# A change to a kernel

A Trainium2 kernel in raw Bass. Each change is traced through the code before it is run; then its result is given, and at the end why.

## The inputs

From the reference program:

~~~python
kernel_name = 'mk_seq_postln_d1_jaxref_r4_0086e5'
~~~

The reference program's inputs, by name, type and shape:

~~~text
L0_attn_q: float32 [1, 4096, 256]
L0_attn_in_proj_weight: float32 [768, 256]
L0_attn_in_proj_bias: float32 [768]
L0_attn_out_w: float32 [256, 256]
L0_attn_out_b: float32 [256]
L0_attn_rel_pe: float32 [129, 16]
L0_ffn_wqkv: float32 [2, 256, 1536]
L0_ffn_q_scale: float32 [2, 64]
L0_ffn_k_scale: float32 [2, 64]
L0_ffn_wo: float32 [2, 512, 256]
L0_ffn_ln_g: float32 [2, 256]
L0_ffn_ln_b: float32 [2, 256]
L0_ffn_w1: float32 [2, 256, 1364]
L0_ffn_b1: float32 [2, 1364]
L0_ffn_w2: float32 [2, 682, 256]
L0_ffn_b2: float32 [2, 256]
~~~

## The kernel

This version passes the check below. Parts that the changes do not touch are left out, as marked.

~~~python
from contextlib import ExitStack
import concourse.bass as bass
from concourse import mybir
F32 = mybir.dt.float32
BF16 = mybir.dt.bfloat16
F32R = mybir.dt.float32r
ACT = mybir.ActivationFunctionType
ALU = mybir.AluOpType
AX = mybir.AxisListType
P = 128
N = 4096
E = 256
KE = E // P
TILES = N // P
LN_EPS = 1e-5
HEADS = 16
D = E // HEADS
CLIP = 64
GROUP = P // D
CH = 512
CHUNKS = N // CH
TPC = CH // P
# ... lines 23 to 28 left out
VW = D + 1
WIN_TILES = TILES + TPC - 1
SLAB = 2 * P
# ... lines 32 to 35 left out
BLOCK_W = BLOCK_U - 1 + P
UG = BLOCK_U // 2
def project_heads(nc, x_T, w_in_T, b_in, pe_edges, q_parts, k_parts, v_wide):
    with ExitStack() as ctx:
        sb = lambda name, shape, dt=F32: ctx.enter_context(nc.sbuf_tensor(name, shape, dt))
        sem = lambda name: ctx.enter_context(nc.semaphore(name))
        weights = sb("in_weights", [P, KE, 3 * E])
        v_bias = sb("v_bias", [1, E])
        ones_row = sb("ones_row", [1, P])
        qk_bias = sb("qk_bias", [P, 4])
        edges = sb("edges", [P, 2])
        bias = sb("unit_bias", [P, 6])
        x_in = sb("x_in", [P, 2, KE, CH])
# ... lines 49 to 54 left out
        consts_in = sem("consts_in")
        x_loaded = [sem(f"x_loaded{i}") for i in range(2)]
        ones_set = sem("ones_set")
# ... lines 58 to 133 left out
        def _(act):
# ... lines 135 to 150 left out
            for n in range(CHUNKS):
# ... lines 152 to 157 left out
                for half in range(2):
                    ins = act.activation(v_stage[:, :, n * TPC + 2 * half:n * TPC + 2 * half + 2, 0:D],
# ... lines 160 to 163 left out
        def _(dve):
# ... lines 165 to 168 left out
            for unit in range(2):
                for side in range(2):
                    ins = dve.tensor_tensor(bias[:, 2 + 2 * unit + side:3 + 2 * unit + side],
                                            qk_bias[:, 2 + unit:3 + unit], edges[:, 1 - side:2 - side],
                                            ALU.add)
            ins.then_inc(bias_made, 1)
# ... lines 175 to 183 left out
            def take_low(n, v):
                at = n * 6 + v
                dve.wait_ge(mid_done, at + 1)
                dve.tensor_tensor(part[:, n % 2, 2, v, :], rest[:, v % 2, :], part[:, n % 2, 1, v, :], ALU.subtract
                                  ).then_inc(low_done, 1)
            for n in range(CHUNKS):
                for v in range(6):
                    take_rest(n, v)
# ... lines 192 to 198 stand in the diff
    SLOT_SCORES = ((0, 1), (2, 3), (), ())
    ORDER = (5, 6, 7, 8, 0, 9, 1, 10, 2, 11, 3, 4, 12, 13, 14, 15, 16, 17, 18, 19, 20, 31,
# ... lines 201 to 207 left out
    with ExitStack() as ctx:
        sb = lambda name, shape, dt=F32: ctx.enter_context(nc.sbuf_tensor(name, shape, dt))
        ps = lambda name, shape, dt=F32: ctx.enter_context(nc.psum_tensor(name, shape, dt))
        sem = lambda name: ctx.enter_context(nc.semaphore(name))
# ... lines 212 to 214 left out
        values = [sb(f"values{i}", [P, TILES, VW]) for i in range(2)]
# ... lines 216 to 220 left out
        probs = [sb(f"probs{i}", [P, 2, CH]) for i in range(4)]
# ... lines 222 to 224 left out
        L_COLS = 3 * P - 1 - 3 * PAD
        ext = sb("table_ext", [D, R_COLS + L_COLS])
# ... lines 227 to 233 stand in the diff
        out_sum = sb("out_sum", [P, TPC, VW])
        group_max = [sb(f"group_max{i}", [P, MAX_GROUPS]) for i in range(2)]
        row_max = sb("row_max", [P, TPC])
        max_parts = sb("max_parts", [P, TPC, MROWS], BF16)
        out_copy = sb("out_copy", [P, CH])
        inv_sum = sb("inv_sum", [P, TPC, 1])
        scores = [ps(f"scores{i}", [P, 2, CH]) for i in range(2)]
        out_ps = ps("out_ps", [P, CH])
        shared_ps = [ps(f"shared_ps{i}", [P, CH]) for i in range(3)]
        max_uses = [("max", i) for i in range(MAX_GROUPS)]
        SHARED_USES = (max_uses[:4] + [("bias", 0)] + max_uses[4:8] + [("bias", 1)]
# ... lines 245 to 250 stand in the diff
        cleared = sem("cleared")
        ident_ready = sem("ident_ready")
        PIECES = ((0, 8, 5), (8, 16, 7), (16, 24, 12), (24, WIN_TILES, 15))
        keys_in = [[sem(f"keys_in{i}_{j}") for j in range(4)] for i in range(2)]
# ... lines 255 to 276 left out
        normed = sem("normed")
# ... lines 278 to 281 left out
        def _(sp):
            sp.dma_start(table_raw[:], rel_T).then_inc(consts_in, 16)
            sp.dma_start(ident_f[:], ident).then_inc(consts_in, 16)
            def load_keys(n, par, j):
                h, c = place(n)
                a, b, _ = PIECES[j]
                row = 0
                for run in K_RUNS:
                    rows = run * D
# ... lines 291 to 306 left out
            def load_values(n, par):
                h, c = place(n)
                sp.dma_start(values[par][:], v_wide[bass.ds(h, 1), :, bass.ds(c * (TPC * VW), TILES * VW)]
                             ).then_inc(values_in[par], 16)
            for par in range(2):
                load_queries(par, par)
                load_max_queries(par, par)
# ... lines 314 to 319 stand in the diff
                for which in range(run):
# ... lines 321 to 323 left out
            with sp.Fori(0, TOTAL // 2 - 1) as m:
                for par in range(2):
# ... lines 326 to 328 left out
                    for j in range(4):
                        sp.wait_ge(scores_ready, n * PAIRS + PIECES[j][2] + 1)
                        load_keys(n + 2, par, j)
# ... lines 332 to 337 stand in the diff
                pool.memset(near_window[i][:], 0.0).then_inc(cleared, 1)
                pool.memset(near_bias[:, i, 0, :], 0.0).then_inc(cleared, 1)
                pool.memset(near_bias[:, i, TILES + 1, :], 0.0).then_inc(cleared, 1)
# ... lines 341 to 708 left out
def layernorm_params(dve, pool, stats, mean, rstd, scratch, expo, step, first):
    tiles = stats.shape[1]
    if dve is not None:
        a, b = stats[:, :, 1], stats[:, :, 4]
        dve.tensor_tensor(mean, a, b, ALU.add).then_inc(step, 1)
        dve.tensor_tensor(scratch, a, b, ALU.subtract).then_inc(step, 1)
        dve.wait_ge(step, first + 2)
        dve.tensor_scalar(mean, mean, 0.5, None, ALU.mult).then_inc(step, 1)
        dve.tensor_tensor(scratch, scratch, scratch, ALU.mult).then_inc(step, 1)
        dve.tensor_tensor(rstd, stats[:, :, 2], stats[:, :, 5], ALU.add).then_inc(step, 1)
        dve.wait_ge(step, first + 5)
        dve.tensor_scalar(scratch, scratch, 0.25, LN_EPS, ALU.mult, ALU.add).then_inc(step, 1)
        dve.wait_ge(step, first + 6)
        dve.scalar_tensor_tensor(out=rstd, in0=rstd, scalar=1.0 / E, in1=scratch, op0=ALU.mult,
                                 op1=ALU.add).then_inc(step, 1)
    if pool is not None:
        pool.wait_ge(step, first + 7)
        pool.tensor_tensor(rstd, rstd, expo[:, 0:tiles], ALU.pow).then_inc(step, 1)
    return first + 8
def layernorm_params(dve, pool, stats, mean, rstd, scratch, expo, step, first):
    tiles = stats.shape[1]
    if dve is not None:
        a, b = stats[:, :, 1], stats[:, :, 4]
        dve.tensor_tensor(mean, a, b, ALU.add).then_inc(step, 1)
        dve.tensor_tensor(scratch, a, b, ALU.subtract).then_inc(step, 1)
        dve.wait_ge(step, first + 2)
        dve.tensor_scalar(mean, mean, 0.5, None, ALU.mult).then_inc(step, 1)
        dve.tensor_tensor(scratch, scratch, scratch, ALU.mult).then_inc(step, 1)
        dve.tensor_tensor(rstd, stats[:, :, 2], stats[:, :, 5], ALU.add).then_inc(step, 1)
        dve.wait_ge(step, first + 5)
        dve.tensor_scalar(scratch, scratch, 0.25, LN_EPS, ALU.mult, ALU.add).then_inc(step, 1)
        dve.wait_ge(step, first + 6)
        dve.scalar_tensor_tensor(out=rstd, in0=rstd, scalar=1.0 / E, in1=scratch, op0=ALU.mult,
                                 op1=ALU.add).then_inc(step, 1)
    if pool is not None:
# ... lines 744 to 848 stand in the diff
INNER = LHEADS * LD
KI = INNER // P
HID = 682
HT = -(-HID // P)
HTAIL = HID - (HT - 1) * P
FULL = (HT - 1) * P
GATE_AT = 64
W1_COLS = 2 * FULL + GATE_AT + HTAIL
RING = 4
BATCH = 4
# ... lines 859 to 885 stand in the diff
        v_kept = [sb(f"v_kept{i}", [P, INNER]) for i in range(RING)]
        k_T = [sb(f"k_T{i}", [P, KI, P]) for i in range(2)]
# ... lines 888 to 890 left out
        turn = sb("turn", [P, 4 * LD])
        top = sb("top", [P, LHEADS])
        shift = sb("shift", [P, LHEADS])
        total = sb("total", [P, LHEADS, 1])
        inv_total = sb("inv_total", [P, LHEADS, 1])
        with ExitStack() as turn_ctx:
            win = lambda name, shape: turn_ctx.enter_context(nc.sbuf_tensor(name, shape, F32))
            tile_in = [win(f"win_tile{i}", [P, E]) for i in range(2)]
# ... lines 899 to 913 left out
        hidden = sb("hidden", [P, HT, CH])
        end_sum = sb("end_sum", [P, BATCH, E])
        end_stats = sb("end_stats", [P, BATCH, 6])
        end_mean, end_rstd, end_scratch = (sb(f"end_{n}", [P, BATCH]) for n in ("mean", "rstd", "scratch"))
        stats = sb("layer_stats", [P, BATCH, 6])
# ... lines 919 to 931 stand in the diff
                 "half_ready half_T_ready carried half_T_kept half_back h_left h_right h_stats step h_normed "
                 "h_T_ready h_T_kept h_scaled h_low w1_rounded w1_split up_ready gate_ready hidden_ready down_ready batch_done "
                 "past_cleared bias_added first_in end_added end_counted end_step end_normed stored").split()
        S = type("Semaphores", (), {n: sem("l_" + n) for n in names})
        from_one = (S.batch_done, S.down_ready, S.exp_done, S.h_T_kept, S.h_T_ready, S.h_right, S.half_back,
# ... lines 937 to 942 left out
        LAYER = TILES
# ... lines 944 to 968 left out
        @block.sync
# ... lines 970 to 990 stand in the diff
                    sp.dma_start(stage[:, :, dst:dst + cols],
                                 w_1[one, :, col:col + cols].rearrange("a (k p) n -> p (a k) n", p=P)
                                 ).then_inc(staged_in, 16)
                sp.dma_start(w2[:, 0:HT - 1, :], w_2[one, 0:full].rearrange("a (k p) n -> p (a k) n", p=P)
# ... lines 995 to 1004 left out
                sp.dma_start(b2[:], b_2[one].partition_broadcast(P)).then_inc(ffn_w_in, 16)
                sp.dma_start(gb[:], ln_gb[one].rearrange("a g (k p) -> p (a g) k", p=P),
                             allow_slow_non_contiguous=True).then_inc(ffn_w_in, 16)
                if l < DEPTH - 1:
                    sp.wait_ge(S.w1_split, l + 1)
# ... lines 1010 to 1016 stand in the diff
                sp.dma_start(out.rearrange("(t p) e -> p t e", p=P)[:, i * BATCH:(i + 1) * BATCH, :],
                             end_sum[:]).then_inc(S.stored, 16)
# ... lines 1019 to 1038 stand in the diff
                               ).then_inc(tables_in, 16)
            def rotate(g, par):
                pool.wait_ge(S.norm_guard, g + 2)
                pool.tensor_tensor(norm[par][:], norm[par][:],
                                   expo[:, 0:2 * LHEADS].rearrange("p (h a) -> p h a", a=1),
                                   ALU.pow).then_inc(S.norm_ready, 1)
                pool.wait_ge(S.turned_b, g * 2 + 2)
# ... lines 1046 to 1051 left out
            def take_half(b, g):
                pool.wait_ge(S.half_T_ready, g + 1)
                same(pool, half_in[:], tokens[:, bass.ds(b * BATCH, BATCH), P:E], one).then_inc(S.half_ready, 1)
                pool.wait_ge(S.h_T_ready, g * 2 + 1)
                same(pool, h_tok[:, :, 0:P], tokens[:, bass.ds(b * BATCH, BATCH), 0:P], one).then_inc(S.h_left, 1)
# ... lines 1057 to 1060 left out
            def batch(b, g, par, more, past):
                if more:
                    take_half(b + 1, g + 1)
                if past is not None and not (isinstance(past, int) and past < 0):
                    end_power(past)
# ... lines 1066 to 1072 stand in the diff
                take_half(0, l * BATCHES)
                batches(pool, l, batch)
            end_power(BATCHES - 1)
        @block.tensor
        def _(pe):
            def turn_tile(g, par):
                pe.wait_ge(S.tile_ready, g + 1)
                pe.wait_ge(S.v_taken, g + 1)
                for k in range(KE):
                    mm = pe.transpose(v_ps[:, k * P:(k + 1) * P], tile_in[par][:, k * P:(k + 1) * P], ident_f[:])
                mm.then_inc(S.hT_ready, 1)
            def project(g, par):
                pe.wait_ge(S.hT_kept, g + 1)
                pe.wait_ge(S.hT_low, g + 1)
# ... lines 1087 to 1185 left out
            def up(g, par, i):
                tail = i == HT - 1
                rows = GATE_AT + HTAIL if tail else P
# ... lines 1189 to 1199 left out
            def go_down(g, more):
                pe.wait_ge(S.batch_done, g + 1)
                for w in range(BATCH):
                    res = down[w // 2][:, (w % 2) * E:(w % 2 + 1) * E]
                    for i in range(HT):
                        rows = P if i < HT - 1 else HTAIL
# ... lines 1206 to 1212 left out
            def batch(b, g, par, more, past):
                for i in range(HT):
                    up(g, par, i)
                    if more and i == 0:
                        turn_half(g + 1)
# ... lines 1218 to 1229 stand in the diff
                pe.wait_ge(S.win_done, l * LAYER + LAYER + 1)
                pe.wait_ge(ffn_w_in, l * FFN_DMAS + FFN_DMAS)
# ... lines 1232 to 1237 left out
                pe.wait_ge(S.batch_done, l * BATCHES + BATCHES + 1)
        @block.scalar
        def _(act):
            def keep_hT(g, par):
                act.wait_ge(S.hT_ready, g + 3)
                act.activation(hT_a[0][par][:], v_ps[:, 0:P], ACT.Copy)
                act.activation(hT_b[0][1 - par][:, 0:1], v_ps[:, 2 * P - 1:2 * P], ACT.Copy)
                act.activation(hT_b[0][par][:, 1:P + 1], v_ps[:, P:2 * P], ACT.Copy).then_inc(S.hT_kept, 1)
# ... lines 1246 to 1260 left out
            def exps(g, par):
# ... lines 1262 to 1264 left out
                for h in range(LHEADS):
                    head = slot(h)
                    ins = act.activation(prob[:, h, :], sim[:, h, :], ACT.Exp, bias=shift[:, head:head + 1],
                                         scale=norm[par][:, head, :], accum_out=total[:, h, :])
                    if h % 4 == 3:
                        ins.then_inc(S.exp_done, 1)
            def keep_o(g):
                act.wait_ge(S.o_T_ready, g + 1)
# ... lines 1273 to 1279 stand in the diff
            def window(w, g, at, before, more):
# ... lines 1281 to 1290 left out
                act.activation(prob_T[:, 0:LHEADS, :].rearrange("p (a b) n -> p a (b n)", a=2), quad[:, 0:2, :],
                               ACT.Copy).then_inc(S.prob_T_act, 1)
# ... lines 1293 to 1304 left out
            def keep_h(g, par, k):
                act.wait_ge(S.h_T_ready, g * 2 + k + 2)
                act.activation(h_hi[par][:, k, :], bank[1 - k][:], ACT.Identity, scale=gb[:, 0, k:k + 1],
                               bias=gb[:, 1, k:k + 1]).then_inc(S.h_T_kept, 1)
            def batch(b, g, par, more, past):
                for i in range(HT):
                    rows = P if i < HT - 1 else HTAIL
# ... lines 1312 to 1314 left out
                    act.activation(gate[0:rows, i % 2, :], gate_ps, ACT.Gelu,
                                   bias=b1[0:rows, 1, i:i + 1]).then_inc(S.gate_ready, 1)
                    if more and i == 0:
                        keep_half(g + 1)
                for k in range(KE):
                    if more:
                        keep_h(g + 1, 1 - par, k)
            act.wait_ge(set_up, SET_UP)
# ... lines 1323 to 1330 stand in the diff
                take_v(l * LAYER, 0)
                keep_qk(l * LAYER, 0)
# ... lines 1333 to 1341 left out
        def _(dve):
            dve.memset(squares[:], 0.0).then_inc(set_up, 1)
            dve.sem_inc(S.hT_ready, 2)
            dve.sem_inc(S.hidden_ready, 2)
            def keep_low(g, par):
                dve.wait_ge(S.hT_kept, g + 1)
# ... lines 1348 to 1391 left out
            def divide_o(g):
                dve.wait_ge(S.pv_ready, g + 1)
                dve.wait_ge(S.total_inv, g + 2)
                for half in range(2):
                    heads = slice(4 * half, 4 * half + 4)
                    ins = dve.tensor_tensor(o_tok[:, heads, :].rearrange("p (a b) d -> p b a d", b=2),
# ... lines 1398 to 1400 left out
                                            .to_broadcast([P, 2, 2, LD]), ALU.mult)
                ins.then_inc(S.o_ready, 1)
            def add_o(w, g):
                dve.wait_ge(S.wo_ready, g + 1)
# ... lines 1405 to 1413 stand in the diff
                                  ).then_inc(S.w1_split, 1)
            def keep_h_low(g, par):
                dve.wait_ge(S.h_low, g * 2 + 1)
                for k in range(KE):
                    dve.wait_ge(S.h_T_kept, g * 2 + k + 2)
                    dve.tensor_scalar(h_exact[:, k, :], bank[1 - k][:], gb[:, 0, k:k + 1], gb[:, 1, k:k + 1],
                                      ALU.mult, ALU.add).then_inc(S.h_scaled, 1)
                for k in range(KE):
                    dve.wait_ge(S.h_scaled, g * 2 + k + 1)
                    dve.tensor_tensor(h_lo[par][:, k, :], h_exact[:, k, :], h_hi[par][:, k, :].bitcast(F32),
                                      ALU.subtract).then_inc(S.h_low, 1)
            def window(w, g, at, before, more):
# ... lines 1426 to 1430 left out
                for h in range(LHEADS):
# ... lines 1432 to 1434 left out
                    ins = dve.tensor_tensor_reduce(sim[:, h, :], quad[:, h // 2, (h % 2) * SLAB:(h % 2 + 1) * SLAB],
                                                   mask[:, which, :], 1.0, LOWEST, ALU.add, ALU.max,
                                                   top[:, slot(h):slot(h) + 1])
                ins.then_inc(S.top_ready, 1)
                dve.wait_ge(S.top_ready, g + 1)
                dve.scalar_tensor_tensor(out=shift[:], in0=top[:], scalar=-1.0, in1=norm[par][:, 0:LHEADS, 0],
                                         op0=ALU.mult, op1=ALU.mult).then_inc(S.shift_ready, 1)
# ... lines 1442 to 1452 left out
                dve.reciprocal(inv_total[:], total[:]).then_inc(S.total_inv, 1)
# ... lines 1454 to 1459 stand in the diff
                    split_w1(g // LAYER)
# ... lines 1461 to 1463 left out
            def count_batch(g):
                dve.wait_ge(S.half_back, g + 2)
                dve.wait_ge(S.h_left, g + 1)
                dve.tensor_copy(h_tok[:, :, P:E], bank[0][:].rearrange("p (b n) -> p b n", n=P)).then_inc(S.h_right, 1)
                dve.wait_ge(S.h_right, g + 2)
                for i in range(BATCH):
                    ins = dve.bn_stats(stats[:, i, :], h_tok[:, i, :])
                ins.then_inc(S.h_stats, 1)
                dve.wait_ge(S.h_stats, g + 1)
                layernorm_params(dve, None, stats, mean[:], rstd[:], scratch[:], expo, S.step, g * 8)
            def norm_batch(g):
                dve.wait_ge(S.step, g * 8 + 8)
                for i in range(BATCH):
                    ins = dve.tensor_scalar(h_tok[:, i, :], h_tok[:, i, :], mean[:, i:i + 1], rstd[:, i:i + 1],
# ... lines 1478 to 1486 left out
            def end_count(b):
                dve.wait_ge(S.end_added, b + 1)
                for i in range(BATCH):
                    ins = dve.bn_stats(end_stats[:, i, :], end_sum[:, i, :])
# ... lines 1491 to 1495 left out
            def end_norm(b):
                dve.wait_ge(S.end_step, b * 8 + 8)
                for i in range(BATCH):
                    ins = dve.tensor_scalar(end_sum[:, i, :], end_sum[:, i, :], end_mean[:, i:i + 1], end_rstd[:, i:i + 1],
                                            ALU.subtract, ALU.mult)
                ins.then_inc(S.end_normed, 1)
            def batch(b, g, par, more, past):
# ... lines 1503 to 1505 left out
                for i in range(HT):
                    rows = P if i < HT - 1 else HTAIL
# ... lines 1508 to 1510 left out
                    dve.scalar_tensor_tensor(out=hidden[0:rows, i, :], in0=quad[0:rows, 2 * (i % 2), :],
                                             scalar=b1[0:rows, 0, i:i + 1], in1=gate[0:rows, i % 2, :],
                                             op0=ALU.add, op1=ALU.mult).then_inc(S.hidden_ready, 1)
# ... lines 1514 to 1522 left out
                dve.tensor_tensor(whole, whole, b2[:].to_broadcast([P, BATCH, E]), ALU.add).then_inc(S.bias_added, 1)
# ... lines 1524 to 1527 left out
                for j in range(2):
# ... lines 1529 to 1538 stand in the diff
                dve.wait_ge(attn_w_in, l * 32 + 32)
                keep_low(l * LAYER, 0)
                scale_table(0, l * LAYER)
                sum_squares(l * LAYER, 0)
                scale_rotate(l * LAYER)
# ... lines 1544 to 1553 left out
def build(nc, ins, out):
    q_parts = nc.dram_tensor("q_parts", [HEADS, 3 * D, N], BF16, kind="Internal").ap()
    k_parts = nc.dram_tensor("k_parts", [HEADS, 3 * D, 2 * N], BF16, kind="Internal").ap()
    v_wide = nc.dram_tensor("v_wide", [HEADS, P, 2 * TILES * VW], F32, kind="Internal").ap()
# ... lines 1558 to 1571 stand in the diff
    half = np.arange(0, LD, 2, dtype=f)
    inv_freq = f(1.0) / np.power(f(10000.0), half / f(LD), dtype=f)
    t = np.arange(N, dtype=f)
    freqs = t[:, None] * inv_freq[None, :]
    base = (half + f(0.4 * LD)) / f(1.4 * LD)
    power = (t - f(N // 2)) / f(P // 2)
    scale = np.power(base[None, :], power[:, None], dtype=f)
    cos, sin = np.cos(freqs), np.sin(freqs)
    both = lambda a, b: np.concatenate([a, b], axis=1)
    rotary = np.concatenate([both(cos * scale, cos * scale), both(cos / scale, cos / scale),
# ... lines 1582 to 1584 left out
    masks = np.stack([hidden | (j < 0), hidden]) * f(-3e37)
# ... lines 1586 to 1606 left out
    ins, feed = {}, {}
# ... lines 1608 to 1610 left out
        ins[name] = nc.dram_tensor(f"in_{name}", a.shape, mybir.dt.from_np(a.dtype), kind="ExternalInput").ap()
# ... lines 1612 to 1615 left out
~~~

## The check

Each version is built for the chip and then run in the instruction-level simulator with its race detector on. The run must end, and the outputs must be finite and agree with the reference within bounds. A version can fail by a data race, a semaphore race, a deadlock, NaN or inf, wrong values, a read of memory that it has not written, or a refusal by the build. The simulator fills memory that was never written with NaN and refuses most reads of bytes that still belong to an earlier tile. The race detector takes semaphore waits and drains, with what follows from them, as order. Queue order serves between TensorE's matmuls and transposes, except in the row-tile case below; on another engine it does not order a compute instruction's write after an earlier compute instruction's read, whatever the distance. It also counts as data races, when nothing orders them, two engines on one PSUM bank and 32-partition quadrant, reads included; two matmuls from different row tiles of one tiling mode into one bank and quadrant; and two Pool instructions in which different Q7 cores both read or both write the same 16 partitions, the cores being counted from each operand's start partition. A wait on an engine's compute instruction covers its earlier compute instructions. Most reads of SBUF or PSUM bytes last written under another tensor's name are refused, padding included.

## Change 1, to the kernel above

~~~diff
--- before.py
+++ after.py
@@ -192,7 +192,7 @@
                     take_low(n, v)
 def same(pool, out, in_, ones):
     return pool.tensor_tensor(out, in_, ones[:].to_broadcast(list(in_.shape)), ALU.mult)
-def attend(nc, q_parts, k_parts, v_wide, rel_T, ident, attn):
+def attend(nc, q_parts, k_parts, v_wide, rel_T, ident, w_out_T, b_out, ident_f, out_weights, out_bias, attn):
     NEXT_GEN = CHUNKS + 1
     LEAD = 16
     TOTAL = HEADS * CHUNKS
@@ -227,7 +227,6 @@
         ext_rest = sb("table_rest", [D, R_COLS + L_COLS])
         ext_part = sb("table_part", [D, 3, R_COLS + L_COLS], BF16)
         ext_rows = sb("table_rows", [ROWS, R_COLS + L_COLS], BF16)
-        ident_f = sb("ident_f", [P, P])
         ident_b = sb("ident_b", [P, P], BF16)
         one_f = sb("one_f", [P, 1, 1])
         one_b = sb("one_b", [ROWS, 1], BF16)
@@ -245,6 +244,7 @@
                        + max_uses[8:ROWS_SLOT] + [("rows", 0)] + max_uses[ROWS_SLOT:] + [("sum", 0)])
         shared = lambda *use: shared_ps[SHARED_USES.index(use) % 3][:]
         consts_in = sem("consts_in2")
+        out_in = sem("out_in")
         table_cut = sem("table_cut")
         table_rows_in = sem("table_rows_in")
         table_ready = sem("table_ready")
@@ -314,6 +314,8 @@
                 for j in range(4):
                     load_keys(par, par, j)
                 load_values(par, par)
+            sp.dma_start(out_weights[:], w_out_T.rearrange("(k p) n -> p k n", p=P)).then_inc(out_in, 16)
+            sp.dma_start(out_bias[:], b_out.rearrange("(a n) -> a n", a=1).partition_broadcast(P)).then_inc(out_in, 16)
             sp.wait_ge(table_cut, 3)
             row = 0
             for run in K_RUNS:
@@ -332,6 +334,7 @@
                     load_queries(n + 2, par)
                     sp.wait_ge(pv_done, n * QUADS + QUADS + 2)
                     load_values(n + 2, par)
+            sp.wait_ge(out_in, 32)
         @block.gpsimd
         def _(pool):
             for i in range(2):
@@ -744,105 +747,145 @@
         pool.wait_ge(step, first + 7)
         pool.tensor_tensor(rstd, rstd, expo[:, 0:tiles], ALU.pow).then_inc(step, 1)
     return first + 8
-def join_heads(nc, x, w_out_T, b_out, ident, tokens, first_norm, first_stored):
+def join_heads(nc, x, rotary, masks, w_qkv, qk_rows, w_o, weights, bias, ident_f, early, tokens, first_norm):
+    PIECE = 4
+    PIECES = TILES // PIECE
+    AHEAD = 2
+    GROUPS = ((0, 8), (8, 16), (16, 24), (24, 28), (28, TILES))
+    GROUP_OF = [g for g, (a, b) in enumerate(GROUPS) for _ in range(a, b)]
+    NORM_AFTER = {13 + i: (i,) for i in range(8)}
+    NORM_AFTER.update({23 + i: (8 + 2 * i, 9 + 2 * i) for i in range(4)})
+    NORM_AFTER.update({29 + i: (16 + i,) for i in range(3)})
     with ExitStack() as ctx:
         sb = lambda name, shape, dt=F32: ctx.enter_context(nc.sbuf_tensor(name, shape, dt))
         sem = lambda name: ctx.enter_context(nc.semaphore(name))
-        weights = sb("out_weights", [P, KE, E])
-        bias = sb("out_bias", [1, E])
-        ones_row = sb("join_ones", [1, P])
-        ident_f = sb("join_ident", [P, P])
-        tile_in = sb("join_tile", [P, 2, E])
-        tile_T = sb("join_tile_T", [P, 2, E])
+        tile_T = [sb(f"join_tile_T{i}", [P, E]) for i in range(4)]
         x_rows = sb("x_rows", [P, TILES, E])
         stats = sb("join_stats", [P, TILES, 6])
-        mean, rstd, scratch, expo = (sb(f"join_{n}", [P, TILES]) for n in ("mean", "rstd", "scratch", "expo"))
-        turned = [ctx.enter_context(nc.psum_tensor(f"join_turned{i}", [P, CH], F32)) for i in range(2)]
-        joined = [ctx.enter_context(nc.psum_tensor(f"join_joined{i}", [P, CH], F32)) for i in range(2)]
-        consts_in = sem("join_consts")
-        ones_set = sem("join_ones_set")
-        x_in = sem("join_x_in")
-        picked = sem("picked")
+        mean, rstd, scratch, shift, expo = (sb(f"join_{n}", [P, TILES])
+                                            for n in ("mean", "rstd", "scratch", "shift", "expo"))
+        turned = [ctx.enter_context(nc.psum_tensor(f"join_turned{i}", [P, CH], F32)) for i in range(4)]
+        joined = [ctx.enter_context(nc.psum_tensor(f"join_joined{i}", [P, CH], F32)) for i in range(4)]
+        x_in = [sem(f"join_x_in{i}") for i in range(PIECES)]
+        expo_set = sem("join_expo_set")
+        x_biased = sem("join_x_biased")
         tile_turned = sem("tile_turned")
         tile_kept = sem("tile_kept")
         tile_joined = sem("tile_joined")
         summed = sem("summed")
         counted = sem("counted")
         step = sem("join_step")
+        mean_turned = sem("join_mean_turned")
+        group_ready = sem("join_group_ready")
         normed = sem("join_normed")
         block = ctx.enter_context(nc.Block())
         @block.sync
         def _(sp):
-            sp.dma_start(weights[:], w_out_T.rearrange("(k p) n -> p k n", p=P)).then_inc(consts_in, 16)
-            sp.dma_start(bias[:], b_out.rearrange("(a n) -> a n", a=1)).then_inc(consts_in, 16)
-            sp.dma_start(ident_f[:], ident).then_inc(consts_in, 16)
-            sp.dma_start(x_rows[:], x.rearrange("(t p) e -> p t e", p=P)).then_inc(x_in, 16)
-            sp.wait_ge(normed, TILES)
-            sp.dma_start(first_norm, tokens[:]).then_inc(first_stored, 16)
+            rows = x.rearrange("(t p) e -> p t e", p=P)
+            for i in range(PIECES):
+                sp.dma_start(x_rows[:, i * PIECE:(i + 1) * PIECE, :], rows[:, i * PIECE:(i + 1) * PIECE, :]
+                             ).then_inc(x_in[i], 16)
+            sp.dma_start(early.w_stage[:].rearrange("p (k n) -> p k n", k=KE),
+                         w_qkv[0:1].rearrange("a (k p) n -> p (a k) n", p=P)).then_inc(early.staged_in, 16)
+            sp.dma_start(early.mask[:], masks.rearrange("m p n -> p m n")).then_inc(early.fixed_in, 16)
+            sp.dma_start(early.rot[:, 0:RING, :], rotary.rearrange("(t p) n -> p t n", p=P)[:, 0:RING, :]
+                         ).then_inc(early.fixed_in, 16)
+            sp.dma_start(early.wo[:], w_o[0:1].rearrange("a (k p) n -> p (a k) n", p=P)
+                         ).then_inc(early.attn_w_in, 16)
+            sp.dma_start(early.qk_row[:], qk_rows[0:1].partition_broadcast(P)).then_inc(early.attn_w_in, 16)
+            for a, b in GROUPS:
+                sp.wait_ge(normed, b)
+                sp.dma_start(first_norm[:, a:b, :], tokens[:, a:b, :]).then_inc(early.first_stored, 16)
         @block.gpsimd
         def _(pool):
-            pool.memset(expo[:], -0.5).then_inc(ones_set, 1)
-            pool.sem_inc(tile_turned, 2)
-            with pool.Fori(0, TILES // 2) as m:
-                for par in range(2):
-                    t = m * 2 + par
-                    pool.wait_ge(tile_turned, t + 1)
-                    pool.tensor_copy(tile_in[:, par, :], tokens[:, bass.ds(t, 1), :]).then_inc(picked, 1)
-            pool.wait_ge(ones_set, 2)
-            layernorm_params(None, pool, stats, mean[:], rstd[:], scratch[:], expo, step, 0)
+            pool.memset(expo[:], -0.5).then_inc(expo_set, 1)
+            pool.wait_ge(expo_set, 1)
+            def add_bias(i):
+                pool.wait_ge(x_in[i], 16)
+                piece = x_rows[:, i * PIECE:(i + 1) * PIECE, :]
+                pool.tensor_tensor(piece, piece, bias[:].to_broadcast([P, PIECE, E]), ALU.add).then_inc(x_biased, 1)
+            def power(g):
+                a, b = GROUPS[g]
+                layernorm_params(None, pool, stats[:, a:b, :], mean[:, a:b], rstd[:, a:b], scratch[:, a:b], expo,
+                                 step, g * 8)
+                pool.wait_ge(step, g * 8 + 8)
+                pool.wait_ge(mean_turned, g + 1)
+                pool.tensor_tensor(shift[:, a:b], shift[:, a:b], rstd[:, a:b], ALU.mult).then_inc(group_ready, 1)
+            for i in range(PIECES):
+                add_bias(i)
+            for g in range(len(GROUPS)):
+                power(g)
         @block.tensor
         def _(pe):
-            pe.wait_ge(consts_in, 48)
-            pe.wait_ge(ones_set, 2)
-            with pe.Fori(0, TILES // 2) as m:
-                for par in range(2):
-                    t = m * 2 + par
-                    pe.wait_ge(picked, t + 1)
-                    pe.wait_ge(tile_kept, t + 1)
-                    for k in range(KE):
-                        mm = pe.transpose(turned[par][:, k * P:(k + 1) * P],
-                                          tile_in[:, par, k * P:(k + 1) * P], ident_f[:])
-                    mm.then_inc(tile_turned, 1)
-                    pe.wait_ge(tile_kept, t + 3)
-                    pe.wait_ge(summed, t + 1)
-                    for k in range(KE):
-                        pe.matmul(joined[par][:, 0:E], tile_T[:, par, k * P:(k + 1) * P],
-                                  weights[:, k, :], start=k == 0, stop=False)
-                    pe.matmul(joined[par][:, 0:E], ones_row[:], bias[:], start=False, stop=True
-                              ).then_inc(tile_joined, 1)
+            def turn(t):
+                if t >= 4:
+                    pe.wait_ge(tile_kept, t - 3)
+                for k in range(KE):
+                    mm = pe.transpose(turned[t % 4][:, k * P:(k + 1) * P], tokens[:, t, k * P:(k + 1) * P], ident_f[:])
+                mm.then_inc(tile_turned, 1)
+            def join(t):
+                pe.wait_ge(tile_kept, t + 1)
+                if t >= 4:
+                    pe.wait_ge(summed, t - 3)
+                for k in range(KE):
+                    mm = pe.matmul(joined[t % 4][:, 0:E], tile_T[t % 4][:, k * P:(k + 1) * P], weights[:, k, :],
+                                   start=k == 0, stop=k == KE - 1)
+                mm.then_inc(tile_joined, 1)
+            for t in range(AHEAD):
+                turn(t)
+            for t in range(TILES):
+                if t + AHEAD < TILES:
+                    turn(t + AHEAD)
+                join(t)
         @block.scalar
         def _(act):
             act.preload_act_table(ACT.Exp)
-            act.sem_inc(tile_kept, 2)
-            with act.Fori(0, TILES // 2) as m:
-                for par in range(2):
-                    t = m * 2 + par
-                    act.wait_ge(tile_turned, t + 3)
-                    act.wait_ge(summed, t + 1)
-                    act.activation(tile_T[:, par, :], turned[par][:, 0:E], ACT.Copy).then_inc(tile_kept, 1)
+            def keep(t):
+                act.wait_ge(tile_turned, t + 1)
+                if t >= 4:
+                    act.wait_ge(tile_joined, t - 3)
+                act.activation(tile_T[t % 4][:], turned[t % 4][:, 0:E], ACT.Copy).then_inc(tile_kept, 1)
+            def normalise(t):
+                act.wait_ge(group_ready, GROUP_OF[t] + 1)
+                act.activation(tokens[:, t, :], tokens[:, t, :], ACT.Identity, scale=rstd[:, t:t + 1],
+                               bias=shift[:, t:t + 1]).then_inc(normed, 1)
+            for t in range(TILES):
+                keep(t)
+                for past in NORM_AFTER.get(t, ()):
+                    normalise(past)
+            act.wait_ge(early.staged_in, 16)
+            act.activation(early.wqkv_hi[:].rearrange("p k n -> p (k n)"), early.w_stage[:], ACT.Copy
+                           ).then_inc(early.w_rounded, 1)
+            for t in range(1 + max(max(past) for past in NORM_AFTER.values()), TILES):
+                normalise(t)
         @block.vector
         def _(dve):
-            dve.memset(ones_row[:], 1.0).then_inc(ones_set, 1)
-            dve.sem_inc(summed, 2)
-            dve.wait_ge(x_in, 16)
-            with dve.Fori(0, TILES // 2) as m:
-                for par in range(2):
-                    t = m * 2 + par
-                    dve.wait_ge(tile_joined, t + 1)
-                    tile = tokens[:, bass.ds(t, 1), :]
-                    dve.tensor_tensor(tile, joined[par][:, 0:E], x_rows[:, bass.ds(t, 1), :], ALU.add
-                                      ).then_inc(summed, 1)
-                    dve.wait_ge(summed, t + 3)
-                    dve.bn_stats(stats[:, bass.ds(t, 1), :], tile).then_inc(counted, 1)
-            dve.wait_ge(counted, TILES)
-            end = layernorm_params(dve, None, stats, mean[:], rstd[:], scratch[:], expo, step, 0)
-            dve.wait_ge(step, end)
-            normalise(dve, tokens, mean, rstd, normed)
-def normalise(dve, tokens, mean, rstd, normed):
-    with dve.Fori(0, TILES) as t:
-        tile = tokens[:, bass.ds(t, 1), :]
-        dve.tensor_scalar(tile, tile, mean[:, bass.ds(t, 1)], rstd[:, bass.ds(t, 1)],
-                          ALU.subtract, ALU.mult).then_inc(normed, 1)
+            def add(t):
+                dve.wait_ge(tile_joined, t + 1)
+                if t % PIECE == 0:
+                    dve.wait_ge(x_biased, t // PIECE + 1)
+                dve.tensor_tensor(tokens[:, t, :], joined[t % 4][:, 0:E], x_rows[:, t, :], ALU.add
+                                  ).then_inc(summed, 1)
+            def count(t):
+                dve.wait_ge(summed, t + 1)
+                dve.bn_stats(stats[:, t, :], tokens[:, t, :]).then_inc(counted, 1)
+                g = GROUP_OF[t]
+                a, b = GROUPS[g]
+                if t == b - 1:
+                    dve.wait_ge(counted, b)
+                    layernorm_params(dve, None, stats[:, a:b, :], mean[:, a:b], rstd[:, a:b], scratch[:, a:b], expo,
+                                     step, g * 8)
+                    dve.wait_ge(step, g * 8 + 7)
+                    dve.tensor_scalar(shift[:, a:b], mean[:, a:b], -1.0, None, ALU.mult).then_inc(mean_turned, 1)
+            for t in range(TILES):
+                add(t)
+                if t > 0:
+                    count(t - 1)
+            count(TILES - 1)
+            dve.wait_ge(early.w_rounded, 1)
+            dve.tensor_tensor(early.wqkv_lo[:].rearrange("p k n -> p (k n)"), early.w_stage[:],
+                              early.wqkv_hi[:].rearrange("p k n -> p (k n)").bitcast(F32), ALU.subtract
+                              ).then_inc(early.w_split, 1)
 DEPTH = 2
 LHEADS = 8
 LD = 64
@@ -859,27 +902,22 @@
 BATCHES = TILES // BATCH
 QK_SCALE = 8.0
 LOWEST = -3.3e38
-def local_layers(nc, w_qkv, qk_rows, w_o, ln_gb, w_1, b_1, w_2, b_2, rotary, masks, ident, tokens, first_norm,
-                 first_stored, out):
+FIRST_STORED = 5 * 16
+def local_layers(nc, w_qkv, qk_rows, w_o, ln_gb, w_1, b_1, w_2, b_2, rotary, ident_f, early, tokens, first_norm, out):
     with ExitStack() as ctx:
         sb = lambda name, shape, dt=F32: ctx.enter_context(nc.sbuf_tensor(name, shape, dt))
         sem = lambda name: ctx.enter_context(nc.semaphore(name))
         bank = [ctx.enter_context(nc.psum_tensor(f"bank{i}", [P, CH], F32)) for i in range(4, 8)]
         quad = ctx.enter_context(nc.psum_tensor("quad", [P, 4, CH], F32))
-        wqkv_hi = sb("wqkv_hi", [P, KE, 3 * INNER], F32R)
-        wqkv_lo = sb("wqkv_lo", [P, KE, 3 * INNER], F32R)
-        wo = sb("wo", [P, KI, E])
         w1_hi = sb("w1_hi", [P, KE, W1_COLS], F32R)
         w1_lo = sb("w1_lo", [P, KE, W1_COLS], F32R)
         w2 = sb("w2", [P, HT, E])
         b2 = sb("b2", [P, 1, E])
         b1 = sb("b1", [P, 2, HT])
         gb = sb("ln_gb", [P, 2, KE])
-        qk_row = sb("qk_row", [P, 4 * LD])
-        rot = sb("rot", [P, TILES, 4 * LD])
-        mask = sb("mask", [P, 2, SLAB])
-        ident_f = sb("layer_ident", [P, P])
-        w_stage = sb("w_stage", [P, KE * 3 * INNER])
+        wqkv_hi, wqkv_lo, w_stage, wo, qk_row, rot, mask = (
+            early.wqkv_hi, early.wqkv_lo, early.w_stage, early.wo, early.qk_row, early.rot, early.mask)
+        fixed_in, staged_in, attn_w_in = early.fixed_in, early.staged_in, early.attn_w_in
         flat = lambda t: t[:].rearrange("p k n -> p (k n)")
         hT_a = [[sb(f"hT_a_{n}{i}", [P, P], F32R) for i in range(2)] for n in ("hi", "lo")]
         hT_b = [[sb(f"hT_b_{n}{i}", [P, P + 1], F32R) for i in range(2)] for n in ("hi", "lo")]
@@ -919,13 +957,11 @@
         mean, rstd, scratch = (sb(f"layer_{n}", [P, BATCH]) for n in ("mean", "rstd", "scratch"))
         expo = sb("layer_expo", [P, TILES])
         one = sb("one", [P, 1, 1])
-        fixed_in = sem("fixed_in")
         set_up = sem("set_up")
-        attn_w_in = sem("attn_w_in")
-        staged_in = sem("staged_in")
+        one_set = sem("one_set")
         ffn_w_in = sem("ffn_w_in")
         tables_in = sem("tables_in")
-        names = ("tile_ready hT_ready hT_kept hT_low w_rounded w_split qkv_ready squared v_taken turn_ready turned_a turned_b norm_guard "
+        names = ("tile_ready hT_ready hT_kept hT_low qkv_ready squared v_taken turn_ready turned_a turned_b norm_guard "
                  "norm_ready rot_sum k_added rotated qk_T_ready qk_T_kept sim_ready sim_seen top_ready shift_ready "
                  "exp_done prob_T_ready prob_T_act prob_T_dve pv_ready total_inv o_ready o_T_ready o_T_kept "
                  "wo_ready win_done "
@@ -970,21 +1006,15 @@
         def _(sp):
             for semaphore in from_one:
                 sp.sem_inc(semaphore, 1)
-            sp.dma_start(ident_f[:], ident).then_inc(fixed_in, 16)
-            sp.dma_start(mask[:], masks.rearrange("m p n -> p m n")).then_inc(fixed_in, 16)
-            tables = rotary.rearrange("(t p) n -> p t n", p=P)
-            sp.dma_start(rot[:, 0:RING, :], tables[:, 0:RING, :]).then_inc(fixed_in, 16)
             for l in range(DEPTH):
-                sp.wait_ge(S.win_done, l * LAYER + 1)
                 one = bass.ds(l, 1)
-                if l == 0:
-                    sp.dma_start(w_stage[:].rearrange("p (k n) -> p k n", k=KE),
-                                 w_qkv[one].rearrange("a (k p) n -> p (a k) n", p=P)).then_inc(staged_in, 16)
-                sp.dma_start(wo[:], w_o[one].rearrange("a (k p) n -> p (a k) n", p=P)).then_inc(attn_w_in, 16)
-                sp.dma_start(qk_row[:], qk_rows[one].partition_broadcast(P)).then_inc(attn_w_in, 16)
+                if l > 0:
+                    sp.wait_ge(S.win_done, l * LAYER + 1)
+                    sp.dma_start(wo[:], w_o[one].rearrange("a (k p) n -> p (a k) n", p=P)).then_inc(attn_w_in, 16)
+                    sp.dma_start(qk_row[:], qk_rows[one].partition_broadcast(P)).then_inc(attn_w_in, 16)
                 sp.wait_ge(S.batch_done, l * BATCHES + 1)
                 full = FULL
-                sp.wait_ge(S.w_split, l + 1)
+                sp.wait_ge(early.w_split, l + 1)
                 stage = w_stage[:, 0:KE * W1_COLS].rearrange("p (k n) -> p k n", k=KE)
                 for dst, col, cols in ((0, 0, FULL), (FULL, HID, FULL), (2 * FULL, FULL, HTAIL),
                                        (2 * FULL + GATE_AT, HID + FULL, HTAIL)):
@@ -1010,7 +1040,7 @@
                     sp.dma_start(w_stage[:].rearrange("p (k n) -> p k n", k=KE),
                                  w_qkv[l + 1:l + 2].rearrange("a (k p) n -> p (a k) n", p=P)).then_inc(staged_in, 16)
             sp.wait_ge(S.win_done, DEPTH * LAYER + 1)
-            sp.wait_ge(first_stored, 16)
+            sp.wait_ge(early.first_stored, FIRST_STORED)
             sp.dma_start(rot[:], first_norm).then_inc(S.first_in, 16)
             for i in range(BATCHES):
                 sp.wait_ge(S.end_normed, i + 1)
@@ -1019,20 +1049,23 @@
             sp.wait_ge(S.stored, 16 * BATCHES)
         FFN_DMAS = 8 * 16
         STAGED = 5 * 16
-        SET_UP = 7
+        SET_UP = 6
         @block.gpsimd
         def _(pool):
+            def pick(w, g, par):
+                pool.wait_ge(S.hT_ready, g + 1)
+                same(pool, tile_in[par][:].rearrange("p (a n) -> p a n", a=1), tokens[:, bass.ds(w, 1), :], one
+                     ).then_inc(S.tile_ready, 1)
+            pool.memset(one[:], 1.0).then_inc(one_set, 1)
+            pool.wait_ge(one_set, 1)
+            pool.wait_ge(S.batch_done, 1)
+            pick(0, 0, 0)
             pool.memset(expo[:], -0.5).then_inc(set_up, 1)
-            pool.memset(one[:], 1.0).then_inc(set_up, 1)
             pool.memset(k_T[1][:], 0.0).then_inc(set_up, 1)
             pool.memset(v_kept[RING - 1][:], 0.0).then_inc(set_up, 1)
             pool.memset(norm_weight[:, 0:LHEADS, :], QK_SCALE ** -2).then_inc(set_up, 1)
             pool.memset(norm_weight[:, LHEADS:, :], 1.0).then_inc(set_up, 1)
             pool.wait_ge(set_up, SET_UP)
-            def pick(w, g, par):
-                pool.wait_ge(S.hT_ready, g + 1)
-                same(pool, tile_in[par][:].rearrange("p (a n) -> p a n", a=1), tokens[:, bass.ds(w, 1), :], one
-                     ).then_inc(S.tile_ready, 1)
             def load_tables():
                 pool.wait_ge(attn_w_in, 32)
                 pool.dma_start(rot[:, RING:, :], rotary.rearrange("(t p) n -> p t n", p=P)[:, RING:, :]
@@ -1066,7 +1099,8 @@
             load_tables()
             for l in range(DEPTH):
                 pool.wait_ge(S.batch_done, l * BATCHES + 1)
-                pick(0, l * LAYER, 0)
+                if l > 0:
+                    pick(0, l * LAYER, 0)
                 rotate(l * LAYER, 0)
                 windows(pool, l, window)
                 pool.wait_ge(S.win_done, l * LAYER + LAYER + 1)
@@ -1218,12 +1252,12 @@
                     if more and i == 1:
                         turn_back(g + 1)
                 go_down(g, more)
-            pe.wait_ge(fixed_in, 48)
-            pe.wait_ge(set_up, SET_UP)
             for l in range(DEPTH):
+                turn_tile(l * LAYER, 0)
+                if l == 0:
+                    pe.wait_ge(set_up, SET_UP)
                 pe.wait_ge(attn_w_in, l * 32 + 32)
-                pe.wait_ge(S.w_split, l + 1)
-                turn_tile(l * LAYER, 0)
+                pe.wait_ge(early.w_split, l + 1)
                 project(l * LAYER, 0)
                 turn_qk(l * LAYER)
                 windows(pe, l, window)
@@ -1273,7 +1307,7 @@
                 act.activation(o_T[:].rearrange("p i n -> p (i n)"), o_ps[:], ACT.Copy).then_inc(S.o_T_kept, 1)
             def round_qkv(l):
                 act.wait_ge(staged_in, l * STAGED + 16)
-                act.activation(flat(wqkv_hi), w_stage[:], ACT.Copy).then_inc(S.w_rounded, 1)
+                act.activation(flat(wqkv_hi), w_stage[:], ACT.Copy).then_inc(early.w_rounded, 1)
             def round_w1(l):
                 act.wait_ge(staged_in, l * STAGED + STAGED)
                 act.activation(flat(w1_hi), w_stage[:, 0:KE * W1_COLS], ACT.Copy).then_inc(S.w1_rounded, 1)
@@ -1323,8 +1357,6 @@
             for l in range(DEPTH):
                 act.preload_act_table(ACT.Exp)
                 act.wait_ge(attn_w_in, l * 32 + 32)
-                if l == 0:
-                    round_qkv(0)
                 act.wait_ge(S.past_cleared, l + 1)
                 keep_hT(l * LAYER, 0)
                 square(l * LAYER)
@@ -1405,9 +1437,9 @@
                 tile = tokens[:, bass.ds(w, 1), :]
                 dve.tensor_tensor(tile, o_ps[:, 0:E], tile, ALU.add).then_inc(S.win_done, 1)
             def split_qkv(l):
-                dve.wait_ge(S.w_rounded, l + 1)
+                dve.wait_ge(early.w_rounded, l + 1)
                 dve.tensor_tensor(flat(wqkv_lo), w_stage[:], flat(wqkv_hi).bitcast(F32), ALU.subtract
-                                  ).then_inc(S.w_split, 1)
+                                  ).then_inc(early.w_split, 1)
             def split_w1(l):
                 dve.wait_ge(S.w1_rounded, l + 1)
                 dve.tensor_tensor(flat(w1_lo), w_stage[:, 0:KE * W1_COLS], flat(w1_hi).bitcast(F32), ALU.subtract
@@ -1454,6 +1486,8 @@
                 dve.wait_ge(S.prob_T_ready, g * 2 + 3)
                 dve.tensor_copy(prob_T[:, LHEADS:, :].rearrange("p (a b) n -> p a (b n)", a=2), quad[:, 2:4, :]
                                 ).then_inc(S.prob_T_dve, 1)
+                if isinstance(w, int) and w == 1 and g == 1:
+                    dve.wait_ge(early.first_stored, FIRST_STORED)
                 if before:
                     add_o(w - 1, g - 1)
                 if isinstance(w, int) and w == LAYER - 3:
@@ -1529,10 +1563,10 @@
                     tiles = tokens[:, bass.ds(b * BATCH + 2 * j, 2), :]
                     ins = dve.tensor_tensor(tiles, bank[2 + j][:].rearrange("p (b n) -> p b n", n=E), tiles, ALU.add)
                 ins.then_inc(S.batch_done, 1)
-            dve.wait_ge(fixed_in, 48)
-            dve.wait_ge(first_stored, 16)
+            dve.wait_ge(fixed_in, 32)
             for l in range(DEPTH):
-                split_qkv(l)
+                if l > 0:
+                    split_qkv(l)
                 dve.memset(hT_b[0][0][:, 0:1].bitcast(F32), 0.0)
                 dve.memset(hT_b[1][0][:, 0:1].bitcast(F32), 0.0)
                 dve.memset(half_T[:, BATCH * P:BATCH * P + 1], 0.0).then_inc(S.past_cleared, 1)
@@ -1558,14 +1592,24 @@
     first_norm = nc.dram_tensor("first_norm", [P, TILES, E], F32, kind="Internal").ap()
     with ExitStack() as ctx:
         project_heads(nc, ins["x_T"], ins["w_in_T"], ins["b_in"], ins["pe_edges"], q_parts, k_parts, v_wide)
-        first_stored = ctx.enter_context(nc.semaphore("first_stored"))
-        tokens = ctx.enter_context(nc.sbuf_tensor("tokens", [P, TILES, E], F32))
-        attend(nc, q_parts, k_parts, v_wide, ins["rel_T"], ins["ident"], tokens)
-        join_heads(nc, ins["x"], ins["w_out_T"], ins["b_out"], ins["ident"], tokens, first_norm,
-                   first_stored)
+        sb = lambda name, shape, dt=F32: ctx.enter_context(nc.sbuf_tensor(name, shape, dt))
+        tokens = sb("tokens", [P, TILES, E])
+        ident_f = sb("ident_f", [P, P])
+        out_weights = sb("out_weights", [P, KE, E])
+        out_bias = sb("out_bias", [P, 1, E])
+        attend(nc, q_parts, k_parts, v_wide, ins["rel_T"], ins["ident"], ins["w_out_T"], ins["b_out"], ident_f,
+               out_weights, out_bias, tokens)
+        names = "first_stored fixed_in staged_in attn_w_in w_rounded w_split".split()
+        early = type("Early", (), {**{n: ctx.enter_context(nc.semaphore("early_" + n)) for n in names}, "rot":
+                                   sb("rot", [P, TILES, 4 * LD]), "mask": sb("mask", [P, 2, SLAB]),
+                                   "w_stage": sb("w_stage", [P, KE * 3 * INNER]), "wo": sb("wo", [P, KI, E]),
+                                   "qk_row": sb("qk_row", [P, 4 * LD]),
+                                   "wqkv_hi": sb("wqkv_hi", [P, KE, 3 * INNER], F32R),
+                                   "wqkv_lo": sb("wqkv_lo", [P, KE, 3 * INNER], F32R)})
+        join_heads(nc, ins["x"], ins["rotary"], ins["masks"], ins["w_qkv"], ins["qk_rows"], ins["w_o"], out_weights,
+                   out_bias, ident_f, early, tokens, first_norm)
         local_layers(nc, ins["w_qkv"], ins["qk_rows"], ins["w_o"], ins["ln_gb"], ins["w_1"], ins["b_1"],
-                     ins["w_2"], ins["b_2"], ins["rotary"], ins["masks"], ins["ident"], tokens, first_norm,
-                     first_stored, out)
+                     ins["w_2"], ins["b_2"], ins["rotary"], ident_f, early, tokens, first_norm, out)
 def shape_constants():
     import numpy as np
     f = np.float32
~~~

### Trace

1. The hunks, in order.
 - `attend` takes `ident_f`, `out_weights` and `out_bias` from outside. Two SP DMAs on a new semaphore `out_in` fill the last two, and SP waits for 32.
 - `join_heads` is rewritten. It has four `tile_T`, four `turned` and four `joined` banks, five `GROUPS`, and new `shift`, `x_in[i]`, `x_biased`, `mean_turned` and `group_ready`. Normalisation moves to ScalarE in the order of `NORM_AFTER`, early loads go into `early.*`, and `first_norm` is stored in five DMAs.
 - `local_layers` takes the buffers and six semaphores from `early`. `SET_UP` goes from 7 to 6, the first `pick` and `turn_tile` move earlier, and the layer-0 QKV rounding and splitting leave.
 - `first_stored` is now waited for as 80, by SP and by DVE at window 1.
 - `build` allocates the shared buffers.

2. Early buffers: who writes and who waits?
 - `out_weights` and `out_bias` are loaded before `sp.wait_ge(out_in, 32)`, so the attend block cannot leave them in flight.
 - `ident_f` keeps its load on `consts_in`.
 - `w_stage` is waited for by ScalarE with `early.staged_in, 16`.
 - `mask` and the first part of `rot` add 32 to `fixed_in`, matched by `dve.wait_ge(fixed_in, 32)`.
 - `wo` and `qk_row` add 32 to `attn_w_in`, matched by the layer-0 waits for 32.
 - The names persist across both functions, so no byte changes its tensor name. This closes.

3. Space in `join_heads`. PSUM is four `turned` plus four `joined` at 2 KiB each, exactly the 16 KiB of eight banks. The printed SBUF is about 111 KiB shared (`tokens` 32, `rot` 32, three 12 KiB weight buffers and smaller ones) plus about 38 KiB of its own, under 208 KiB. `local_layers` grows by the 3 KiB of `out_weights` and `out_bias`; its full total rests on omitted lines.

4. The PE and ScalarE rings.
 - `turn(4)` waits `tile_kept >= 1`, so `turned[0]` has been read.
 - `keep(4)` waits `tile_joined >= 1`, so `tile_T[0]` has been consumed.
 - `join(4)` waits `summed >= 1`, so `joined[0]` has been read.
 - At t=31 the waits are `tile_kept >= 28`, `tile_joined >= 28` and `summed >= 28`, the same distance of four.
 - The `add(t)` overwrites `tokens[:, t, :]` after `tile_joined`, which follows the transposes of t on PE.
 - The bank uses close.

5. Can `NORM_AFTER` deadlock? After `keep(13)` ScalarE needs `group_ready >= 1`. That needs `count(7)`, which runs after `add(8)`, so `keep(8)` suffices. After `keep(23)` it needs group 1, complete after `add(16)`. After `keep(29)` it needs group 2, complete after `add(24)`. Each demand lies behind tiles already kept, so no cycle exists.

6. Normalisation operands. `count` waits `summed`, and the group waits `counted, b` before the statistics are read. Pool computes `shift * rstd` after `mean_turned`, and ScalarE waits `group_ready`. The Identity activation has [P,1] scale and bias, which the Trainium skill's ScalarE page allows as pointer operands. GpSimd touches only SBUF here. These are legal.

7. The shared semaphore `step`: two engines increment it, seven times on DVE and once on Pool per group. In `power(g)`, Pool waits `first + 7`, issues the `pow` with `.then_inc(step, 1)`, then does `pool.wait_ge(step, g * 8 + 8)`. Can DVE's first increment for group g+1 meet that wait in place of the `pow`?
 DVE itself never waits for the eighth increment at the end of a group. It waits only `g * 8 + 7` and then writes `shift`. Any ordering must come indirectly, through ScalarE's `group_ready` wait delaying a later `keep`.

8. The indirect order, group by group.
 - g=0: group 1 starts in `count(15)`, after `add(16)`, which needs `keep(16)`. That follows `normalise(0)` after `keep(13)`, which waited `group_ready >= 1`. Pool's wait for 8 is past, so this is ordered.
 - g=1: group 2 starts in `count(23)`, after `add(24)`, which needs `keep(24)`. That follows `normalise(8)` after `keep(23)`, which waited `group_ready >= 2`. Ordered.
 - g=2: group 3 is tiles 24 to 27 and starts in `count(27)`, after `add(28)`, which needs `keep(28)`. The first wait for `group_ready >= 3` is in `normalise(16)`, placed after `keep(29)` by `29 + i: (16 + i,)`. So `keep(28)` needs only groups 0 and 1.

9. Other paths for g=2. `x_biased` comes from `add_bias`, all issued before `power(0)`, so it says nothing of `power(2)`. PE waits only `tile_kept` and `summed`. DVE's own first wait in group 3 is `first + 2` = 26, after two unguarded increments. With `step` at 23, the addition of the means can raise it to 24 and the subtraction to 25 while Pool's `pow` is still running.
 Pool's `wait_ge(step, 24)` can therefore be met by DVE, and Pool could then read `rstd[:, 16:24]` before its `pow` has landed. DVE's wait for 26 does need the `pow` increment, but it comes too late to protect the wait for 24.

10. g=3 has the same fault. Group 4 starts in `count(31)`, after `add(31)`. ScalarE by then has waited at most `group_ready >= 3`, since tiles 19 and up are normalised after the last `keep`. DVE's first increment of group 4 can raise `step` from 31 to 32, which is Pool's wait for 32.

11. Remaining places in `local_layers`.
 - `SET_UP`: Pool's five remaining memsets and DVE's `squares` make 6, and `one` moved to `one_set`.
 - `turn_tile` still waits `tile_ready` and `v_taken`.
 - `first_stored` totals 5 × 16 = 80, and both waits ask for the full total.
 - The write of `tokens` by `add_o(0, 0)` follows the new DVE wait at window 1. Whether `w` is a Python integer there is decided in `windows`, which is left out.
 - `w_rounded` and `w_split` start at 1 from the join, so layer 1 asks for 2 as before.

12. Weighing. Buffers, banks and the ring waits close. The one open point is `step`: for groups 2 and 3 the increments of two engines can meet the same Pool wait with nothing ordering them. Timing would usually favour Pool, since DVE has four tiles to process first, but only waits and drains, with what follows from them, count as order. The possible stale `rstd` read is a consequence of that ambiguous wait. The forecast is a semaphore race at Pool's wait for `step` 24.

Verdict before the run: it fails with a semaphore race (chance of passing: 21 in 100).

### Result

The version failed with a semaphore race.

~~~text
SemaphoreRace: DVE (I-6770) increments semaphore 179:join_step from 24 to 25 and is not ordered after Pool (I-6215)'s wait for it >= 24, which can be met by Pool (I-6213) (incremented it to 24) and also by this update: on hardware the wait may pass after either.
~~~

## Trying a fix

Steps 8 and 9 found it: `join_step` is `step`, DVE's 24 to 25 is group 3's first increment, and Pool's wait for 24 is group 2's in `power`. Step 10 adds group 4. DVE needs a wait on Pool's previous group; `group_ready` follows Pool's wait itself.

~~~diff
--- before.py
+++ after.py
@@ -874,4 +874,6 @@
                 if t == b - 1:
                     dve.wait_ge(counted, b)
+                    if g > 0:
+                        dve.wait_ge(group_ready, g)
                     layernorm_params(dve, None, stats[:, a:b, :], mean[:, a:b], rstd[:, a:b], scratch[:, a:b], expo,
                                      step, g * 8)
~~~

Pool raises `group_ready` to g only after its wait for `step` at g * 8, so every DVE increment of group g now follows that wait, in groups 3 and 4 too. No cycle arises: `power(g - 1)` needs only `mean_turned` at g, already raised by DVE. The remaining risk is a fault hidden so far, most likely in the early start of `local_layers` or in its space total. Chance of passing: 82 in 100.

The patched version passed the check.

The pass confirms that ordering DVE's next group after Pool's wait cures the race. Groups 1 and 2 had that order already, through ScalarE. In groups 3 and 4 the wait gives up the overlap of DVE's `layernorm_params` with Pool's `pow` and `shift` product; a wait for `step` at `g * 8`, which was not tried, would hold DVE less. The forecast says that `power(g - 1)` "needs only `mean_turned` at g": it also waits for `step` at `g * 8 - 1`, a count reached by then, since DVE waits for it before it writes `shift`, and at `g * 8`, which Pool's own `pow` raises. The patched version was not run on a chip.

## Why change 1 failed

The rule comes from the message: no increment that is unordered with a wait may be able to meet it in place of an increment that the wait counts. An increment is safe when it is ordered after the wait, or after the increments that the wait counted. Before the change one call covered all tiles and DVE waited for `end`; no later `step` increment followed.

Chip harm is unclear: an early pass frees only the next Pool instruction, on the same partitions, and the stale-read warning on the Trainium skill's GPSIMD Engine Reference page concerns partitions that a different core wrote.

The trace in hindsight. The cause is the one forecast, and steps 7 to 9 decided it.

One slip, in step 9: "DVE's own first wait in group 3 is `first + 2`". `dve.wait_ge(counted, b)`, with b=28, comes earlier, as do the waits in `add` and `count`. They order DVE after ScalarE, PE, itself or, through `x_biased`, Pool's earlier `add_bias`, not after Pool's third group, so the finding stands.

Step 10's wait for 32 has the same form; the message does not reach it, and the patched version orders it too. The stale `rstd` read in step 9 is not shown by the run. Step 3's `local_layers` total and step 11's integer `w` rested on left-out lines; the patched version builds and passes with both unchanged.

To carry over. When a one-shot sequence whose semaphore is raised by two engines is split into groups, check for each group whether the other engine's first increment of the next group is ordered after the wait or after the increments that it counted, tracing that order through the actual loop schedule of the engines between.
